# A change to a kernel

A Trainium2 kernel in raw Bass. Each change is traced through the code before it is run; then its result is given, and at the end why.

## The inputs

From the reference program:

~~~python
kernel_name = 'mk_gnn_resnorm_d4_gnn_r32_5c7e2c'
~~~

The reference program's inputs, by name, type and shape:

~~~text
x: float32 [3125, 96]
src: int32 [103125]
dst: int32 [103125]
edge_attr_96: float32 [103125, 96]
edge_weight: float32 [103125]
L0_gnn_weight: float32 [96, 96]
L0_gnn_bias: float32 [96]
L1_gnn_W1: float32 [96, 96]
L1_gnn_b1: float32 [96]
L1_gnn_W2: float32 [96, 96]
L1_gnn_b2: float32 [96]
L1_gnn_W3: float32 [96, 96]
L1_gnn_b3: float32 [96]
L2_gnn_W1: float32 [96, 96]
L2_gnn_b1: float32 [96]
L2_gnn_W2: float32 [96, 96]
L2_gnn_b2: float32 [96]
L2_gnn_gn1_w: float32 [96]
L2_gnn_gn1_b: float32 [96]
L2_gnn_gn1_a: float32 [96]
L2_gnn_gn2_w: float32 [96]
L2_gnn_gn2_b: float32 [96]
L2_gnn_gn2_a: float32 [96]
L3_gnn_Wq: float32 [96, 96]
L3_gnn_bq: float32 [96]
L3_gnn_Wk: float32 [96, 96]
L3_gnn_bk: float32 [96]
L3_gnn_We: float32 [96, 96]
L3_gnn_be: float32 [96]
L3_gnn_Wv: float32 [96, 96]
L3_gnn_bv: float32 [96]
~~~

## The kernel

This version passes the check below. Parts that the changes do not touch are left out, as marked.

~~~python
from contextlib import ExitStack
import numpy as np
import concourse.bass as bass
from concourse import mybir
F32 = mybir.dt.float32
BF16 = mybir.dt.bfloat16
I32 = mybir.dt.int32
ALU = mybir.AluOpType
ACT = mybir.ActivationFunctionType
AX = mybir.AxisListType
P = 128
HALF_P = P // 2
N = 3125
D = 96
E = 103125
HEADS = 8
HD = D // HEADS
NT = -(-N // P)
NPAD = NT * P
LAST = N - (NT - 1) * P
COLS = 3136
BANK = 512
# ... lines 23 to 25 left out
PB = 5
G = 8
NG = -(-E // (P * G))
ET = NG * G
EPAD = ET * P
# ... lines 31 to 36 left out
LANES = N // NT
# ... lines 38 to 43 left out
QPARTS = 3
Q_LANES = QPARTS * SPAN_Q
NQ = ET // Q4
SLOTS = 8
ROUNDS = NQ // SLOTS
ROWW = D + HEADS
# ... lines 50 to 56 left out
class Phase:
# ... lines 58 to 63 left out
    def sb(self, name, shape, dt=F32):
        return self.stack.enter_context(self.nc.sbuf_tensor(f"{self.name}_{name}", shape, dt))
    def ps(self, name, shape):
        return self.stack.enter_context(self.nc.psum_tensor(f"{self.name}_{name}", shape, F32))
    def sem(self, name):
        self.sems.append(self.nc.alloc_semaphore(f"{self.name}_{name}"))
        return self.sems[-1]
# ... lines 71 to 86 left out
def reaches(step, n):
    return not isinstance(step, int) or step >= n
def later(i, s, n):
    return i + (s + n) // SLOTS, (s + n) % SLOTS
def build_adjacency(nc, key, w_cols, src_flat, dst_flat, key_dram, dstf_dram, adj):
    ctx = ExitStack()
    with ctx:
        mem = Phase(nc, ctx, "build_adjacency")
# ... lines 95 to 106 left out
        before = mem.sb("before", [P, P], BF16)
# ... lines 108 to 129 left out
        block = ctx.enter_context(nc.Block())
        @block.sync
        def _(sp):
# ... lines 133 to 138 left out
            def load(g, s):
                keys = key_dram[bass.ds(g * (G * P), G * P)].partition_broadcast(P)
                sp.dma_start(keyrow[:, s, :], keys).then_inc(row_landed[s], 16)
# ... lines 142 to 150 left out
        def _(act):
            act.wait_ge(zero_ready, 1)
            zeros = zero[:, :].unsqueeze(1).broadcast_to((P, 2, COLS))
            rows = adj[0:DUMP, :].rearrange("(t p c) two -> t p (c two)", p=P, c=COLS)
            with act.Fori(0, NT) as t:
                act.dma_start(rows[bass.ds(t, 1)].squeeze(0).rearrange("p (a c) -> p a c", a=2),
                              zeros).then_inc(zeroed, 16)
            act.dma_start(adj[DUMP:CELLS, :].rearrange("(p a) two -> p (a two)", p=P),
                          zero[:, 0:4 * G]).then_inc(zeroed, 16)
# ... lines 160 to 271 left out
def layer_norm_stats(nc, dve, act_mem, x, mean, sd, var_ready, sd_ready, n):
    st, dif, var = act_mem
# ... lines 274 to 291 left out
        last = nc.vector.tensor_scalar(out[:, t, :], x[:, t, :], mean[:, t:t + 1], sd[:, t:t + 1], ALU.subtract, ALU.mult)
    return last
def first_pass(nc, x_nm, adj, adj_count, adj_weight, x, agg):
    ctx = ExitStack()
    with ctx:
        mem = Phase(nc, ctx, "first_pass")
# ... lines 298 to 314 left out
        block = ctx.enter_context(nc.Block())
# ... lines 316 to 319 left out
        def _(sp):
            sp.dma_start(x[:], x_nm).then_inc(loaded, 16)
            def load(t, s):
                sp.dma_start(pair[:, s], rows[bass.ds(t, 1)].squeeze(0)).then_inc(pair_landed[s], 16)
            def store(t, s):
                sp.wait_ge(counts_ready, t + 1)
                sp.dma_start(count_rows[bass.ds(t, 1)].squeeze(0), count[:, s]).then_inc(stored[s], 16)
                sp.wait_ge(weights_ready, t + 1)
                sp.dma_start(weight_rows[bass.ds(t, 1)].squeeze(0), weight[:, s]).then_inc(stored[s], 16)
# ... lines 329 to 407 left out
    ctx = ExitStack()
    with ctx:
        mem = Phase(nc, ctx, "add_edges")
# ... lines 411 to 455 left out
        block = ctx.enter_context(nc.Block())
# ... lines 457 to 495 left out
        def _(pool):
            nc.gpsimd.iota(iota_i[:], pattern=[[1, PLACES]], base=0, channel_multiplier=0).then_inc(iota_ready, 1)
            for b in range(NT - 2):
                pool.wait_ge(converted, b + 1)
                nc.gpsimd.memset(strip[:, 0, :, slot(b)], 0.0).then_inc(cleared, 1)
                pool.wait_ge(weights_stored[b % SLOTS_B], 16 * (b // SLOTS_B + 1))
                nc.gpsimd.memset(strip[:, 1, :, slot(b)], 0.0).then_inc(cleared, 1)
# ... lines 503 to 711 left out
def graph_layers(nc, w_blocks, c_blocks, weights, rows, columns, kvq_w, kvq_b, kv_dram, q3_dram, ident, ci, x, eps, last_stored):
# ... lines 713 to 716 left out
    CHUNKS = NT // PB
    D3 = 3 * D
    ctx = ExitStack()
    with ctx:
        mem = Phase(nc, ctx, "graph_layers")
# ... lines 722 to 747 left out
        st = mem.sb("st", [P, 6])
        mv = mem.sb("mv", [P, 2])
        sd = mem.sb("sd", [P, 1])
# ... lines 751 to 788 left out
        var_ready = mem.sem("var_ready")
        sd_ready = mem.sem("sd_ready")
# ... lines 791 to 804 left out
        out_ready = mem.sem("out_ready")
# ... lines 806 to 818 left out
        block = ctx.enter_context(nc.Block())
        L = LANES
# ... lines 821 to 830 left out
        def chunk(c):
            return slice(PB * c, PB * (c + 1))
# ... lines 833 to 835 left out
        def _(sp):
            c_rows = c_blocks[:, L + 1, :].rearrange("b (t c) -> t b c", c=P)[:, :, 0:L]
            def load(j):
                if count_job(j):
                    n, s = c_index(j), c_index(j) % C_SLOTS
                    if n >= C_SLOTS:
                        before = n - C_SLOTS if n - C_SLOTS < NT else n - C_SLOTS + 3 * NT
                        sp.wait_ge(acc_done, before + 1)
                    sp.dma_start(c_tab[s][:].rearrange("p t c -> p (t c)"), c_blocks[j % NT]).then_inc(c_landed[s], 16)
                else:
                    n, s = w_index(j), w_index(j) % W_SLOTS
                    if n >= W_SLOTS:
                        sp.wait_ge(acc_done, j - W_SLOTS + 1)
                    sp.dma_start(w_tab[s][:].rearrange("p t c -> p (t c)"), w_blocks[j % NT]).then_inc(w_landed[s], 16)
# ... lines 850 to 895 left out
        def _(act):
# ... lines 897 to 910 left out
            def deviation(b):
                act.wait_ge(var_ready, b + 1)
                nc.scalar.activation(sd[:], mv[:, 1:2], ACT.Sqrt, bias=eps[:, 0:1]).then_inc(sd_ready, 1)
# ... lines 914 to 927 left out
            for k in range(PASSES):
                for b in range(NT):
# ... lines 930 to 938 left out
                    if k == 0:
                        if b > 0:
                            deviation(b - 1)
                        if b == 2:
                            act.wait_ge(dis_max, 1)
                            nc.scalar.activation(dis[:], dis[:], ACT.Sqrt).then_inc(dis_sqrt, 1)
# ... lines 945 to 950 left out
                    elif k == 3:
                        act.wait_ge(var_ready, NT + b + 1)
                        nc.scalar.activation(sd[:], mv[:, 1:2], ACT.Sqrt, bias=eps[:, 0:1]).then_inc(sd_ready, 1)
# ... lines 954 to 958 left out
                if k > 3:
                    i = k - 4
                    act.wait_ge(gvar_ready, i + 1)
                    nc.scalar.activation(gs[:, 1:2], gs[:, 0:1], ACT.Sqrt, bias=eps[0:D, 1:2]).then_inc(gsd_ready, 1)
# ... lines 963 to 968 left out
                    for c in range(CHUNKS):
# ... lines 970 to 975 left out
                        else:
# ... lines 977 to 979 left out
                            nc.scalar.activation(sd5[:], var5[:], ACT.Sqrt, bias=eps[:, 0:1]).then_inc(sd5_ready, 1)
                            act.wait_ge(shift5_ready, c + 1)
                            for u in range(PB):
                                done = nc.scalar.activation(x[0:L, PB * c + u, :], y5[c % 2][0:L, u, :], ACT.Identity,
                                                            bias=shift5[0:L, u:u + 1], scale=sd5[0:L, u:u + 1])
                            done.then_inc(out_ready, 1)
# ... lines 986 to 990 left out
        def _(pe):
            def turned(j):
                if count_job(j):
# ... lines 994 to 996 left out
                    nc.tensor.transpose(turn[j % 2][0:D, 0:L], h[j % 2][0:L, :], ident[0:L, 0:L]).then_inc(h_turned, 1)
# ... lines 998 to 1013 left out
            def x_turn(j):
                if j // NT == 3:
# ... lines 1016 to 1019 left out
                    nc.tensor.transpose(turn[j % 2][0:D, 0:L], x[0:L, b, :], ident[0:L, 0:L]).then_inc(x_turned, 1)
            def main(j, t):
# ... lines 1022 to 1032 left out
                if b == 0:
                    if k == 0 and t % PB == 0:
                        pe.wait_ge(g3_ready, t // PB + 1)
                    if k == 4:
                        pe.wait_ge(g3_ready, CHUNKS + t + 1)
                    if k == 5 and t % PB == 0:
                        pe.wait_ge(g3_ready, CHUNKS + NT + t // PB + 1)
                return nc.tensor.matmul(acc[j % 2][:, 0:D3], c_tab[s][0:L, t, :], g3[0:L, t, :], start=t == 0, stop=t == NT - 1)
            pe.wait_ge(consts_ready, 1)
            for j in range(JOBS):
# ... lines 1043 to 1071 left out
                if b == NT - 1 and k > 3:
                    turned(j)
                    product(j)
                    def half(c):
                        pe.wait_ge(hT_ready, CHUNKS * (k - 3) + c + 1)
                        if c >= 2 and k == 4:
                            pe.wait_ge(rest_ready, CHUNKS + c - 1)
# ... lines 1079 to 1084 left out
                    def out_turn(c):
                        pe.wait_ge(out_ready, c + 1)
# ... lines 1087 to 1113 left out
        def _(dve):
# ... lines 1115 to 1118 left out
            def split(n, source):
                dve.wait_ge(piece_ready, 2 * n + 1)
                nc.vector.tensor_tensor(rest[n % 2][0:L], source, g3[0:L, chunk(n % CHUNKS), 0:D], ALU.subtract).then_inc(rest_ready, 1)
            def split_on(n):
                dve.wait_ge(piece_ready, 2 * n + 2)
                nc.vector.tensor_tensor(g3[0:L, chunk(n % CHUNKS), 2 * D:D3], rest[n % 2][0:L], g3[0:L, chunk(n % CHUNKS), D:2 * D],
                                        ALU.subtract).then_inc(g3_ready, 1)
# ... lines 1126 to 1133 left out
            dve.sem_inc(consts_ready, 1)
            def scaled(c):
                nc.vector.tensor_tensor(y5[c % 2][0:L], x[0:L, chunk(c), :], spread(ci, c), ALU.mult).then_inc(hT_ready, 1)
# ... lines 1137 to 1153 left out
            dve.sem_inc(cj_max, 1)
# ... lines 1155 to 1159 left out
            def sums(j):
# ... lines 1161 to 1170 left out
                else:
                    nc.vector.reduce_sum(h[j % 2][0:L], pieces, axis=AX.X).then_inc(sums_read, 1)
                    dve.drain()
                    dve.sem_inc(h_ready, 1)
            def normalise(j, n):
                b = j % NT
                a = y[j % 2]
                nc.vector.bn_stats(st[0:L], a[0:L])
                dve.drain()
                nc.vector.bn_aggr(mv[0:L], st[0:L])
                dve.drain()
                dve.sem_inc(var_ready, 1)
                dve.wait_ge(sd_ready, n + 1)
                nc.vector.reciprocal(sd[0:L], sd[0:L])
                dve.drain()
                nc.vector.tensor_scalar(x[0:L, b, :], a[0:L], mv[0:L, 0:1], sd[0:L], ALU.subtract, ALU.mult).then_inc(x_ready, 1)
            def finish(j):
# ... lines 1188 to 1210 left out
                nc.vector.tensor_tensor(g3[0:L, b, 2 * D:D3], z[0:L], g3[0:L, b, D:2 * D], ALU.subtract).then_inc(g3_ready, 1)
            def degrees():
# ... lines 1213 to 1219 left out
                dve.sem_inc(dis_max, 1)
# ... lines 1221 to 1225 left out
            def stats(j):
                dve.wait_ge(prod_copied, j - 4 * NT + 1)
                nc.vector.bn_stats(gst[:, j % NT, :], feat[(j // NT) % 2][:, nodes(j % NT)])
# ... lines 1229 to 1251 left out
            def residual(i, c):
                area = slice(c * PB * L, (c + 1) * PB * L)
                dve.wait_ge(relu_ready, CHUNKS * i + c + 1)
# ... lines 1255 to 1258 left out
            def layer_out(c):
                a = y5[c % 2]
                dve.wait_ge(hT_turned, CHUNKS + c + 1)
                nc.vector.tensor_tensor(a[0:L], rows_of(c), x[0:L, chunk(c), :], ALU.add).then_inc(turn_read, 1)
# ... lines 1263 to 1331 left out
def first_layer_out(nc, ws, biases, ident, adj_weight, x, agg, w_deg, eps):
    ctx = ExitStack()
    with ctx:
        mem = Phase(nc, ctx, "first_layer_out")
# ... lines 1336 to 1338 left out
        bias = mem.sb("bias0", [P, D])
# ... lines 1340 to 1344 left out
        stats = (mem.sb("st", [P, NT, 6]), mem.sb("dif", [P, NT]), mem.sb("var", [P, NT]))
        mean = mem.sb("mean", [P, NT])
        sd = mem.sb("sd", [P, NT])
# ... lines 1348 to 1362 left out
        var_ready = mem.sem("var_ready")
        sd_ready = mem.sem("sd_ready")
        block = ctx.enter_context(nc.Block())
        @block.sync
        def _(sp):
            sp.dma_start(w0[:], ws).then_inc(loaded, 16)
            sp.dma_start(bias[:], biases.partition_broadcast(P)).then_inc(loaded, 16)
            blocks = adj_weight.rearrange("n c -> (n c)")[0:(NT - 1) * (P * COLS + P)].rearrange("(t m) -> t m", t=NT - 1)
            whole = blocks[:, 0:P * COLS].rearrange("t (p c) -> p t c", p=P)[:, :, 0:P]
            rest = adj_weight[N - LAST:N, N - LAST:N]
            sp.dma_start(loop[:, 0:NT - 1, :], whole).then_inc(loop_landed, 16)
            sp.dma_start(loop[0:LAST, NT - 1, 0:LAST], rest).then_inc(loop_landed, 16)
            sp.wait_ge(loop_ready, 1)
            sp.dma_start(whole, loop[:, 0:NT - 1, :]).then_inc(loop_stored, 16)
            sp.dma_start(rest, loop[0:LAST, NT - 1, 0:LAST]).then_inc(loop_stored, 16)
            sp.wait_ge(loop_stored, 32)
        @block.scalar
        def _(act):
            act.wait_ge(xT_ps, 1)
            nc.scalar.copy(xT[:], acc[0:D, 0:NPAD]).then_inc(xT_ready, 1)
            act.wait_ge(cj_max, 1)
            nc.scalar.activation(cj[:], cj[:], ACT.Sqrt).then_inc(cj_sqrt, 1)
            act.wait_ge(var_ready, 1)
            nc.scalar.activation(sd[:], stats[2][:], ACT.Sqrt, bias=eps[:, 0:1]).then_inc(sd_ready, 1)
# ... lines 1387 to 1440 left out
def convolutions(nc, adj_count, adj_weight, weights, rows, columns, ident, x, w_deg, eps):
    W_PASSES, C_PASSES = 3, 2
    SLOTS = PB
    NG_READY = NT // PB
    ctx = ExitStack()
    with ctx:
        mem = Phase(nc, ctx, "convolutions")
# ... lines 1448 to 1459 left out
        stats = (mem.sb("st2", [P, NT, 6]), mem.sb("dif2", [P, NT]), mem.sb("var2", [P, NT]))
        mean = mem.sb("mean2", [P, NT])
        sd = mem.sb("sd2", [P, NT])
# ... lines 1463 to 1483 left out
        turned_ps = mem.sem("turned_ps")
        turned_read = mem.sem("turned_read")
        var_ready = mem.sem("var_ready")
        sd_ready = mem.sem("sd_ready")
        block = ctx.enter_context(nc.Block())
# ... lines 1489 to 1491 left out
        def _(sp):
# ... lines 1493 to 1496 left out
            for k in range(8):
                sp.dma_start(cols[:, k:k + 1], columns[k].unsqueeze(1)).then_inc(loaded, 16)
            def load(k, i, j):
                tile = tables[k].rearrange("(t p) c -> t p c", p=P)[bass.ds(SLOTS * i + j, 1)].squeeze(0)
                sp.dma_start(table[:, j, 0:N], tile[:, 0:N]).then_inc(table_landed[j], 16)
# ... lines 1502 to 1509 left out
        def _(act):
            act.wait_ge(dis_max, 1)
            nc.scalar.activation(dis[:], dis[:], ACT.Sqrt).then_inc(dis_sqrt, 1)
            for k in range(PASSES):
                def hand_over(i):
                    act.wait_ge(g_ready, NG_READY * k + i + 1)
                    for j in range(SLOTS):
                        if not (k == 0 and isinstance(i, int)):
                            act.wait_ge(tiles_done, k * NT + SLOTS * i + j - SLOTS + 1)
                        nc.scalar.copy(lhs[j][:], g[:, bass.ds(SLOTS * i + j, 1), :].squeeze(1)).then_inc(lhs_ready, 1)
# ... lines 1520 to 1524 left out
                if k >= W_PASSES:
                    n = k - W_PASSES
                    act.wait_ge(gvar_ready, n + 1)
                    nc.scalar.activation(gs[:, 1:2], gs[:, 0:1], ACT.Sqrt, bias=eps[0:D, 1:2]).then_inc(gsd_ready, 1)
# ... lines 1529 to 1532 left out
                if k in (W_PASSES - 1, PASSES - 1):
                    act.wait_ge(var_ready, 1 if k < W_PASSES else 2)
                    nc.scalar.activation(sd[:], stats[2][:], ACT.Sqrt, bias=eps[:, 0:1]).then_inc(sd_ready, 1)
        @block.tensor
        def _(pe):
# ... lines 1538 to 1540 left out
            for k in range(PASSES):
                if products:
                    pe.wait_ge(product_read, min(products, W_PASSES))
                if turns:
                    pe.wait_ge(turned_read, turns)
# ... lines 1546 to 1568 left out
                if k == W_PASSES - 1:
# ... lines 1570 to 1573 left out
                    last.then_inc(turned_ps, 1)
                    turns += 1
                if k >= W_PASSES:
# ... lines 1577 to 1581 left out
                    last.then_inc(turned_ps, 1)
                    turns += 1
        @block.vector
        def _(dve):
# ... lines 1586 to 1592 left out
            dve.sem_inc(set_up, 1)
# ... lines 1594 to 1600 left out
            for k in range(PASSES):
                dve.wait_ge(sums_ready, k + 1)
                nc.vector.tensor_copy(agg[:, HALF:N], acc[0:D, HALF:N]).then_inc(agg_ready, 1)
                if k < W_PASSES:
# ... lines 1605 to 1629 left out
                    if k == W_PASSES - 1:
# ... lines 1631 to 1633 left out
                        dve.wait_ge(turned_ps, 1)
                        nc.vector.tensor_copy(xT[:], acc[0:D, 0:NPAD]).then_inc(turned_read, 1)
# ... lines 1636 to 1667 left out
                if n == 0:
                    nc.vector.tensor_copy(xT[:, 0:N], agg[:, 0:N])
                    dve.wait_ge(turned_ps, 2)
                    nc.vector.tensor_copy(by_bank(g), node_major(acc)).then_inc(turned_read, 1)
                    dve.drain()
                    dve.sem_inc(g_ready, NG_READY)
                else:
                    dve.wait_ge(turned_ps, 3)
                    nc.vector.tensor_copy(by_bank(tmp), node_major(acc)).then_inc(turned_read, 1)
# ... lines 1677 to 1681 left out
def examine_edges(nc, src_i, dst_i, dst_cols, src_cols, dst_flat, dstf_dram, key, dst_f, rel, minus_node, first_node, is_sorted, ident, eps):
    ctx = ExitStack()
    with ctx:
        mem = Phase(nc, ctx, "examine_edges")
# ... lines 1686 to 1709 left out
        block = ctx.enter_context(nc.Block())
        @block.sync
        def _(sp):
            sp.dma_start(dst_i[:], dst_cols).then_inc(loaded, 16)
            sp.dma_start(src_i[:], src_cols).then_inc(loaded, 16)
            sp.dma_start(fdst_i[:], dst_flat).then_inc(flat_loaded, 16)
            sp.wait_ge(flat_ready, 1)
            sp.dma_start(dstf_dram.rearrange("(p a) -> p a", p=P), fdst[:]).then_inc(flat_stored, 16)
            sp.wait_ge(flat_stored, 16)
        @block.gpsimd
        def _(pool):
            nc.gpsimd.iota(lane_i[:], pattern=[[1, 1]], base=0, channel_multiplier=1).then_inc(lane_ready, 1)
            nc.gpsimd.iota(block_i[:], pattern=[[LANES, NT + 2], [0, 2 * ROUND]], base=-LANES, channel_multiplier=0)
            nc.gpsimd.memset(ident[:], 0.0)
            pool.drain()
            nc.gpsimd.affine_select(out=ident[:], in_=ident[:], compare_op=ALU.not_equal, fill=1.0, base=0,
                                    pattern=[[-1, P]], channel_multiplier=1).then_inc(consts_ready, 1)
        @block.tensor
        def _(pe):
            pe.wait_ge(dst_ready, 1)
            nc.tensor.matmul(ps_first[:, 0:BANK], ones[0:1, :], dst_f[0:1, 0:BANK], start=True, stop=True)
            nc.tensor.matmul(ps_first[:, BANK:ET], ones[0:1, :], dst_f[0:1, BANK:ET], start=True, stop=True).then_inc(first_ps, 1)
            pe.wait_ge(outside_ready, 1)
            nc.tensor.matmul(ps_out[:], ones[:, 0:1], outside[:], start=True, stop=True).then_inc(out_ps, 1)
# ... lines 1734 to 1784 left out
def attention_tables(nc, kvq_w, kvq_b, kv_dram, q_dram, ident, x):
    ctx = ExitStack()
    with ctx:
        mem = Phase(nc, ctx, "attention_tables")
# ... lines 1789 to 1800 left out
        block = ctx.enter_context(nc.Block())
        H = 4 * BANK // P
        @block.sync
        def _(sp):
            sp.dma_start(wkvq[0:D, :], kvq_w).then_inc(loaded, 16)
            sp.dma_start(wkvq[D:D + 1, :], kvq_b).then_inc(loaded, 16)
            sp.wait_ge(ones_ready, 1)
            sp.dma_start(q_dram[NPAD:Q_ROWS, :], zero[:]).then_inc(tables_stored, 16)
            sp.wait_ge(kvq_read[0], NT // 2 + 1)
            sp.wait_ge(kvq_read[1], NT // 2)
            sp.dma_start(kv_dram.rearrange("(t p) c -> p t c", p=P), kvq[:, :, 0:2 * D]).then_inc(tables_stored, 16)
            sp.dma_start(q_dram[0:NPAD, :].rearrange("(t p) c -> p t c", p=P), kvq[:, :, 2 * D:3 * D]).then_inc(tables_stored, 16)
            sp.wait_ge(tables_stored, 48)
        @block.scalar
        def _(act):
            act.wait_ge(xT_ps, 1)
            nc.scalar.copy(xT[0:D, 0:H * P], acc[0:D, 0:H * P]).then_inc(xT_ready, 1)
            act.wait_ge(xT_ps, 2)
            nc.scalar.copy(xT[0:D, H * P:NPAD], acc[0:D, 0:NPAD - H * P]).then_inc(xT_ready, 1)
            for t in range(0, NT, 2):
                act.wait_ge(kvq_ps, t + 1)
                at = (t % 4) * BANK
                nc.scalar.copy(kvq[:, t, :], acc[:, at:at + 3 * D]).then_inc(kvq_read[0], 1)
        @block.tensor
        def _(pe):
            for t in range(NT):
# ... lines 1827 to 1830 left out
                last = nc.tensor.transpose(acc[0:D, at:at + P], x[:, t, :], ident[:])
# ... lines 1832 to 1835 left out
            for t in range(NT):
                if t >= 4:
                    pe.wait_ge(kvq_read[t % 2], t // 2 - 1)
                at = (t % 4) * BANK
                nc.tensor.matmul(acc[:, at:at + 3 * D], xT[:, t * P:(t + 1) * P], wkvq[:], start=True, stop=True).then_inc(kvq_ps, 1)
        @block.vector
        def _(dve):
            nc.vector.memset(zero[:], 0.0)
            nc.vector.memset(xT[D:D + 1, :], 1.0).then_inc(ones_ready, 1)
            for t in range(1, NT, 2):
# ... lines 1846 to 1852 stand in the diff
        iota_i = mem.sb("viota_i", [P, SPAN_Q], I32)
        iota = mem.sb("viota", [P, SPAN_Q])
        wes = mem.sb("vwe", [D + 1, D])
        attr = mem.sb("vattr", [D + 1, SLOTS, Q4 * P])
# ... lines 1857 to 1861 left out
        one = mem.sb("one", [P, 1])
        src4 = [mem.sb(f"vsrc4_{s}", [P, Q4], I32) for s in range(SLOTS)]
        kv = [mem.sb(f"vkv{s}", [P, Q4, 2 * D]) for s in range(SLOTS)]
        prod = mem.sb("vprod", [P, Q4, D])
# ... lines 1866 to 1875 stand in the diff
        one_ready = mem.sem("one_ready")
        edges_landed = [mem.sem(f"edges_landed{s}") for s in range(SLOTS)]
        src_ready = mem.sem("src_ready")
        kv_landed = [mem.sem(f"kv_landed{s}") for s in range(SLOTS)]
# ... lines 1880 to 1883 left out
        clip_ready = mem.sem("clip_ready")
        exp_ready = mem.sem("exp_ready")
        msg_ready = mem.sem("msg_ready")
        sums_ready = mem.sem("sums_ready")
# ... lines 1888 to 1895 stand in the diff
            sp.dma_start(wes[:], we).then_inc(loaded, 16)
            sp.wait_ge(ones_ready, 1)
            q3_rows = q3_dram.rearrange("n (k c) -> (n k) c", k=QPARTS)
            def load(i, s):
                q = SLOTS * i + s
                if reaches(q, SLOTS):
                    sp.wait_ge(far_ready, q - SLOTS + 1)
                    sp.wait_ge(eq_ready, q - SLOTS + 1)
                sp.dma_start(attr[0:D, s, :], attr_T[:, bass.ds(q * (Q4 * P), Q4 * P)]).then_inc(edges_landed[s], 16)
# ... lines 1905 to 1917 stand in the diff
            def gather(i, s):
                q = SLOTS * i + s
                pool.wait_ge(src_ready, q + 1)
                if reaches(q, SLOTS):
                    pool.wait_ge(msg_ready, q - SLOTS + 1)
                pool.sem_inc(past_waits, 1)
                for k in range(Q4):
                    nc.gpsimd.indirect_dma_start(
                        out=kv[s][:, k, :], out_offset=None, in_=kv_dram,
                        in_offset=bass.IndirectOffsetOnAxis(ap=src4[s][:, k:k + 1], axis=0)).then_inc(kv_landed[s], 16)
            for s in range(SLOTS):
                gather(0, s)
            with pool.Fori(1, ROUNDS) as i:
                for s in range(SLOTS):
                    gather(i, s)
            for s in range(NQ - SLOTS * ROUNDS):
                gather(ROUNDS, s)
        @block.scalar
        def _(act):
            def indices(i, s):
                q = SLOTS * i + s
                if reaches(q, SLOTS):
                    act.wait_ge(kv_landed[s], 16 * Q4 * i)
                nc.scalar.activation(src4[s][:], src_i[:, bass.ds(q * Q4, Q4)], ACT.Copy).then_inc(src_ready, 1)
            def turned_hot(i, s):
                q = SLOTS * i + s
                act.wait_ge(edges_landed[s], 48 * (i + 1))
                nc.scalar.activation(far[s % 2][:], drow[:, s, :], ACT.Abs, bias=minus_node[0:Q_LANES, bass.ds(q, 1)]).then_inc(far_ready, 1)
                act.wait_ge(far_ready, q + 1)
                if reaches(q, SLOTS):
                    act.wait_ge(eq_ready, q - SLOTS + 1)
                nc.scalar.activation(hot_T[s][:].rearrange("p k e -> p (k e)"), far[s % 2][:], ACT.Relu, scale=-1.0,
                                     bias=one[0:Q_LANES]).then_inc(hot_T_ready, 1)
            def weigh(i, s):
# ... lines 1952 to 1957 stand in the diff
            turned_hot(0, 0)
            turned_hot(0, 1)
            for s in range(SLOTS):
                weigh(0, s)
                indices(1, s)
                turned_hot(*later(0, s, 2))
            with act.Fori(1, ROUNDS - 1) as i:
# ... lines 1965 to 1979 stand in the diff
            def edges(i, s):
                q = SLOTS * i + s
                pe.wait_ge(edges_landed[s], 48 * (i + 1))
                pe.wait_ge(hot_T_ready, q + 1)
                if reaches(q, 2):
# ... lines 1985 to 1990 left out
            def add_up(i, s):
                q = SLOTS * i + s
                pe.wait_ge(msg_ready, q + 1)
                pe.wait_ge(hot_ready, q + 1)
                if reaches(q, 2):
                    pe.wait_ge(sums_added, q - 1)
# ... lines 1997 to 2022 stand in the diff
            nc.vector.memset(attr[D:D + 1, :, :], 1.0).then_inc(ones_ready, 1)
            nc.vector.memset(sums_T[:], 0.0)
            dve.wait_ge(iota_ready, 1)
            nc.vector.tensor_copy(iota[:], iota_i[:])
            dve.drain()
            def prepare(i, s):
                q = SLOTS * i + s
                if reaches(q, SLOTS):
                    dve.wait_ge(sums_ready, q - SLOTS + 1)
                nc.vector.tensor_tensor(hot[s][:], iota[:].unsqueeze(1).broadcast_to((P, Q4, SPAN_Q)),
                                        rel[:, bass.ds(q * Q4, Q4)].unsqueeze(2).broadcast_to((P, Q4, SPAN_Q)),
                                        ALU.is_equal).then_inc(hot_ready, 1)
            def attend(i, s):
# ... lines 2036 to 2042 left out
                nc.vector.reduce_sum(score[:].rearrange("p k h -> p (k h)"), prod[:].rearrange("p k (h c) -> p (k h) c", c=HD), axis=AX.X)
                dve.drain()
                nc.vector.tensor_scalar(score[:], score[:], CLIP, -CLIP, ALU.min, ALU.max).then_inc(clip_ready, 1)
            def weigh(i, s):
                dve.wait_ge(exp_ready, SLOTS * i + s + 1)
                nc.vector.tensor_tensor(msg[s][:, :, 0:D].rearrange("p k (h c) -> p k h c", c=HD),
                                        kv[s][:, :, D:2 * D].rearrange("p k (h c) -> p k h c", c=HD),
                                        msg[s][:, :, D:ROWW].unsqueeze(3).broadcast_to((P, Q4, HEADS, HD)),
                                        ALU.mult).then_inc(msg_ready, 1)
            def add(i, s):
                q = SLOTS * i + s
# ... lines 2054 to 2059 stand in the diff
                attend(0, s)
                prepare(*later(0, s, 2))
# ... lines 2062 to 2082 stand in the diff
        mem = Phase(nc, ctx, "attention_general")
        dstf = mem.sb("adstf", [P, ET])
        dst_off = mem.sb("adst_off", [P, ET])
        dump_i = mem.sb("adump_i", [P, 1], I32)
        dump = mem.sb("adump", [P, 1])
        before = mem.sb("abefore", [P, P])
        zero = mem.sb("azero", [P, 26 * ROWW])
# ... lines 2090 to 2102 left out
        score = mem.sb("score", [P, Q4, HEADS])
        msg = [mem.sb(f"msg{s}", [P, Q4, ROWW]) for s in range(2)]
        pay = [mem.sb(f"apay{s}", [P, Q4, ROWW]) for s in range(2)]
# ... lines 2106 to 2125 left out
        block = ctx.enter_context(nc.Block())
        CLIP = 5.0 * float(np.sqrt(np.float32(HD)))
        @block.sync
        def _(sp):
            sp.dma_start(wes[:], we).then_inc(loaded, 16)
            sp.wait_ge(attr_ones, 1)
            def load(q, s, first=False):
                if not first:
                    sp.wait_ge(prep_ready, q - 1)
                    sp.wait_ge(e_ready, q - 1)
                sp.dma_start(attr[0:D, s, :], attr_T[:, bass.ds(q * (Q4 * P), Q4 * P)]).then_inc(edges_landed[s], 16)
                sp.dma_start(drow[:, s, :], dstf_dram[bass.ds(q * (Q4 * P), Q4 * P)].partition_broadcast(P)).then_inc(edges_landed[s], 16)
# ... lines 2138 to 2142 left out
            for k in range(Q4):
                sp.wait_ge(row_landed[k], 16 * NQ)
# ... lines 2145 to 2147 left out
        def _(pool):
# ... lines 2149 to 2165 left out
            def scatter(q, s, k):
# ... lines 2167 to 2170 left out
                pool.sem_inc(past_waits, 1)
# ... lines 2172 to 2175 left out
            def step(q, s, first=False):
                pool.wait_ge(prep_ready, q + 1)
                if not first:
                    pool.wait_ge(msg_ready, q - 1)
                pool.sem_inc(past_waits, 1)
                for k in range(Q4):
                    gather(q, s, k)
                    if not isinstance(q, int) or q > 0:
                        if k == 0:
                            pool.wait_ge(pay_ready, q)
                        scatter(q - 1, 1 - s, k)
# ... lines 2187 to 2191 left out
            pool.wait_ge(pay_ready, NQ)
# ... lines 2193 to 2195 left out
        def _(act):
# ... lines 2197 to 2199 left out
            def step(q, s, first=False):
                act.wait_ge(clip_ready, q + 1)
                nc.scalar.activation(msg[s][:, :, D:ROWW], score[:], ACT.Exp, scale=1.0 / float(np.sqrt(np.float32(HD)))).then_inc(exp_ready, 1)
                act.wait_ge(sums_ready, q + 1)
                if not first:
                    for k in range(Q4):
                        act.wait_ge(row_landed[k], 16 * (q - 1))
                nc.scalar.copy(pay[s][:], ps_m[s][:]).then_inc(pay_ready, 1)
# ... lines 2208 to 2300 left out
def attention_out(nc, total, x, eps, out):
    ctx = ExitStack()
    with ctx:
        mem = Phase(nc, ctx, "attention_out")
        stats = (mem.sb("st3", [P, NT, 6]), mem.sb("dif3", [P, NT]), mem.sb("var3", [P, NT]))
        mean = mem.sb("mean3", [P, NT])
        sd = mem.sb("sd3", [P, NT])
        z = mem.sb("z", [P, NT, HEADS])
        res = mem.sb("res", [P, NT, D])
        result = mem.sb("result", [P, NT, D])
        var_ready = mem.sem("var_ready")
        sd_ready = mem.sem("sd_ready")
        out_ready = mem.sem("out_ready")
        out_stored = mem.sem("out_stored")
        block = ctx.enter_context(nc.Block())
        @block.sync
        def _(sp):
            sp.wait_ge(out_ready, 1)
            sp.dma_start(out[0:(NT - 1) * P, :].rearrange("(t p) d -> p t d", p=P), result[:, 0:NT - 1, :]).then_inc(out_stored, 16)
            sp.dma_start(out[(NT - 1) * P:N, :], result[0:LAST, NT - 1, :]).then_inc(out_stored, 16)
            sp.wait_ge(out_stored, 32)
        @block.scalar
        def _(act):
            act.wait_ge(var_ready, 1)
            nc.scalar.activation(sd[:], stats[2][:], ACT.Sqrt, bias=eps[:, 0:1]).then_inc(sd_ready, 1)
        @block.vector
        def _(dve):
            nc.vector.tensor_scalar(z[:], total[:, :, D:ROWW], 1e-6, None, ALU.add)
            dve.drain()
            nc.vector.reciprocal(z[:], z[:])
            dve.drain()
            nc.vector.tensor_tensor(res[:].rearrange("p t (h c) -> p t h c", c=HD),
                                    total[:, :, 0:D].rearrange("p t (h c) -> p t h c", c=HD),
                                    z[:].unsqueeze(3).broadcast_to((P, NT, HEADS, HD)), ALU.mult)
            dve.drain()
# ... lines 2336 to 2413 stand in the diff
    adj = dram("adj", [CELLS, 2])
    adj_count = dram("adj_count", [NPAD, COLS])
    adj_weight = dram("adj_weight", [NPAD, COLS])
    key_dram = dram("key_dram", [EPAD])
    dstf_dram = dram("dstf_dram", [EPAD])
    kv_dram = dram("kv_dram", [NPAD, 2 * D])
    q_dram = dram("q_dram", [Q_ROWS, D])
    sums_dram = [dram(f"sums_dram{i}", [ACC_ROWS, ROWW]) for i in range(NACC)]
    q3_dram = nc.dram_tensor("q3_dram", [N + P, QPARTS * D], BF16).ap()
    w_blocks = dram("w_blocks", [NT, P, NT * LANES])
    c_blocks = nc.dram_tensor("c_blocks", [NT, P, NT * P], BF16).ap()
    columns = [a[f"L2_gnn_{k}"] for k in ("b1", "gn1_w", "gn1_b", "gn1_a", "b2", "gn2_w", "gn2_b", "gn2_a")]
    with (
        nc.sbuf_tensor("ident", [P, P], F32) as ident,
        nc.sbuf_tensor("eps", [P, 2], F32) as eps,
        nc.sbuf_tensor("src_i", [P, ET], I32) as src_i,
        nc.sbuf_tensor("dst_i", [P, ET], I32) as dst_i,
        nc.sbuf_tensor("rel", [P, ET], F32) as rel,
        nc.sbuf_tensor("minus_node", [P, NQ], F32) as minus_node,
        nc.sbuf_tensor("first_node", [1, NQ], I32) as first_node,
        nc.sbuf_tensor("is_sorted", [1, 1], I32) as is_sorted,
        nc.sbuf_tensor("key", [P, ET], F32) as key,
        nc.sbuf_tensor("dst_f", [P, ET], F32) as dst_f,
        nc.sbuf_tensor("ci", [P, NT], F32) as ci,
    ):
        examine_edges(nc, src_i, dst_i, a["dst_cols"], a["src_cols"], a["dst_flat"], dstf_dram, key, dst_f, rel, minus_node, first_node, is_sorted,
                      ident, eps)
        in_order = nc.values_load(is_sorted[0:1, 0:1], min_val=0, max_val=1)
        with nc.If(in_order == 1):
            with nc.sbuf_tensor("x", [P, NT, D], F32) as x:
                last_stored = nc.alloc_semaphore("last_stored")
                add_edges(nc, src_i, key, dst_f, a["w_cols"], a["x_lanes"], ident, ci, x, w_blocks, c_blocks, last_stored)
                graph_layers(nc, w_blocks, c_blocks,
# ... lines 2447 to 2456 stand in the diff
                nc.sbuf_tensor("x_all", [P, NT, D], F32) as x,
                nc.sbuf_tensor("w_deg", [P, NT], F32) as w_deg,
            ):
                with nc.sbuf_tensor("agg", [P, NPAD], F32) as agg:
                    first_pass(nc, a["x_nm"], adj, adj_count, adj_weight, x, agg)
                    first_layer_out(nc, a["L0_gnn_weight"], a["L0_gnn_bias"], ident, adj_weight, x, agg, w_deg, eps)
                convolutions(nc, adj_count, adj_weight,
                             [a[k] for k in ("L1_gnn_W1", "L1_gnn_W2", "L1_gnn_W3", "L2_gnn_W1", "L2_gnn_W2")],
                             [a[k] for k in ("L1_gnn_b1", "L1_gnn_b2", "L1_gnn_b3")], columns, ident, x, w_deg, eps)
                attention_tables(nc, a["kvq_w"], a["kvq_b"], kv_dram, q_dram, ident, x)
                with nc.sbuf_tensor("total_all", [P, NT, ROWW], F32) as total:
                    attention_general(nc, a["attr_T"], a["we"], src_i, dst_i, dstf_dram, kv_dram, q_dram, sums_dram, total)
                    attention_out(nc, total, x, eps, a["out"])
def kernel(**inputs):
# ... lines 2471 to 2506 left out
    result = run_bass_kernel_spmd(nc, [{f"in_{k}": v for k, v in arrays.items()}], core_ids=[0])
    return result.results[0]["out_x"]
~~~

## The check

Each version is built for the chip and then run in the instruction-level simulator with its race detector on. The run must end, and the outputs must be finite and agree with the reference within bounds. A version can fail by a data race, a semaphore race, a deadlock, NaN or inf, wrong values, a read of memory that it has not written, or a refusal by the build. The simulator fills memory that was never written with NaN and refuses most reads of bytes that still belong to an earlier tile.

## Change 1, to the kernel above

~~~diff
--- before.py
+++ after.py
@@ -1846,7 +1846,7 @@
                 dve.wait_ge(kvq_ps, t + 1)
                 at = (t % 4) * BANK
                 nc.vector.tensor_copy(kvq[:, t, :], acc[:, at:at + 3 * D]).then_inc(kvq_read[1], 1)
-def attention_windowed(nc, attr_T, we, src_i, rel, minus_node, first_node, dstf_dram, kv_dram, q3_dram, ident, total):
+def attention_windowed(nc, attr_T, we, src_i, rel, minus_node, first_node, dstf_dram, kv_dram, q3_dram, ident, x, eps, out):
     ctx = ExitStack()
     with ctx:
         mem = Phase(nc, ctx, "attention_windowed")
@@ -1866,10 +1866,17 @@
         score = mem.sb("vscore", [P, Q4, HEADS])
         msg = [mem.sb(f"vmsg{s}", [P, Q4, ROWW]) for s in range(SLOTS)]
         sums_T = mem.sb("sums_T", [ROWW, Q_ROWS])
+        tile_T = mem.sb("tile_T", [ROWW, LANES])
+        z = mem.sb("z", [P, HEADS])
+        res = mem.sb("res", [P, D])
+        st = mem.sb("st", [P, 6])
+        mv = mem.sb("mv", [P, 2])
+        sd = mem.sb("sd", [P, 1])
+        result = mem.sb("result", [P, 2, D])
         ps_e = [mem.ps(f"vps_e{s}", [P, Q4, D]) for s in range(2)]
         ps_q = [mem.ps(f"vps_q{s}", [P, Q4, D]) for s in range(2)]
         ps_s = [mem.ps(f"vps_s{s}", [ROWW, SPAN_Q]) for s in range(2)]
-        ps_t = mem.ps("vps_t", [P, 2, BANK])
+        ps_o = mem.ps("vps_o", [P, BANK])
         loaded = mem.sem("loaded")
         iota_ready = mem.sem("iota_ready")
         ones_ready = mem.sem("ones_ready")
@@ -1888,8 +1895,15 @@
         sums_added = mem.sem("sums_added")
         turned_ps = mem.sem("turned_ps")
         turned_read = mem.sem("turned_read")
+        tile_ready = mem.sem("tile_ready")
+        var_ready = mem.sem("var_ready")
+        sd_ready = mem.sem("sd_ready")
+        out_ready = mem.sem("out_ready")
+        out_stored = [mem.sem(f"out_stored{k}") for k in range(2)]
         past_waits = mem.sem("past_waits")
         block = ctx.enter_context(nc.Block())
+        L = LANES
+        HALF_SLOTS = SLOTS // 2
         CLIP = 5.0 * float(np.sqrt(np.float32(HD)))
         @block.sync
         def _(sp):
@@ -1905,13 +1919,23 @@
                 sp.dma_start(drow[:, s, :], dstf_dram[bass.ds(q * (Q4 * P), Q4 * P)].partition_broadcast(Q_LANES)).then_inc(edges_landed[s], 16)
                 at = sp.value_load(first_node[0:1, bass.ds(q, 1)], min_val=0, max_val=N)
                 sp.dma_start(q_rows[:, s, :], q3_rows[bass.ds(at * QPARTS, Q_LANES), :]).then_inc(edges_landed[s], 16)
-            for s in range(SLOTS):
-                load(0, s)
-            with sp.Fori(1, ROUNDS) as i:
+            def store(t, half):
+                sp.wait_ge(out_ready, t + 1)
+                sp.dma_start(out[bass.ds(t * L, L), :], result[0:L, half, :]).then_inc(out_stored[half], 16)
+            for i in range(3):
                 for s in range(SLOTS):
                     load(i, s)
+            with sp.Fori(0, (ROUNDS - 3) // 2) as h:
+                for half in range(2):
+                    store(2 * h + half, half)
+                    for s in range(SLOTS):
+                        load(2 * h + (half + 3), s)
             for s in range(NQ - SLOTS * ROUNDS):
                 load(ROUNDS, s)
+            for t in range(ROUNDS - 3, NT):
+                store(t, t % 2)
+            for half in range(2):
+                sp.wait_ge(out_stored[half], 16 * (1 + (NT + 1 - half) // 2))
         @block.gpsimd
         def _(pool):
             nc.gpsimd.iota(iota_i[:], pattern=[[1, SPAN_Q]], base=0, channel_multiplier=0).then_inc(iota_ready, 1)
@@ -1952,6 +1976,14 @@
                 act.wait_ge(clip_ready, SLOTS * i + s + 1)
                 nc.scalar.activation(msg[s][:, :, D:ROWW], score[:], ACT.Exp,
                                      scale=1.0 / float(np.sqrt(np.float32(HD)))).then_inc(exp_ready, 1)
+            def deviation(t):
+                act.wait_ge(var_ready, t + 1)
+                nc.scalar.activation(sd[0:L], mv[0:L, 1:2], ACT.Sqrt, bias=eps[0:L, 0:1]).then_inc(sd_ready, 1)
+            def take_tile(t, groups):
+                act.wait_ge(sums_added, groups)
+                if reaches(t, 1):
+                    act.wait_ge(turned_ps, t)
+                nc.scalar.activation(tile_T[:], sums_T[:, bass.ds(t * L, L)], ACT.Copy).then_inc(tile_ready, 1)
             for s in range(SLOTS):
                 indices(0, s)
             act.wait_ge(one_ready, 1)
@@ -1965,15 +1997,25 @@
                 for s in range(SLOTS):
                     weigh(i, s)
                     indices(i + 1, s)
+                    if s == HALF_SLOTS:
+                        take_tile(i - 1, SLOTS * i + HALF_SLOTS)
+                    if s == SLOTS - 1:
+                        deviation(i - 1)
                     turned_hot(*later(i, s, 2))
             for s in range(SLOTS):
                 weigh(ROUNDS - 1, s)
                 if SLOTS * ROUNDS + s < NQ:
                     indices(ROUNDS, s)
+                if s == HALF_SLOTS:
+                    take_tile(ROUNDS - 2, SLOTS * (ROUNDS - 1) + HALF_SLOTS)
+                if s == SLOTS - 1:
+                    deviation(ROUNDS - 2)
                 if SLOTS * (ROUNDS - 1) + s + 2 < NQ:
                     turned_hot(*later(ROUNDS - 1, s, 2))
             for s in range(NQ - SLOTS * ROUNDS):
                 weigh(ROUNDS, s)
+            take_tile(NT - 1, NQ)
+            deviation(NT - 1)
         @block.tensor
         def _(pe):
             pe.wait_ge(loaded, 16)
@@ -1997,26 +2039,29 @@
                 for k in range(Q4):
                     last = nc.tensor.matmul(ps_s[s % 2][:], msg[s][:, k, :], hot[s][:, k, :], start=k == 0, stop=k == Q4 - 1)
                 last.then_inc(sums_ready, 1)
+            def turn_sums(t):
+                pe.wait_ge(tile_ready, t + 1)
+                if reaches(t, 1):
+                    pe.wait_ge(turned_read, t)
+                nc.tensor.transpose(ps_o[0:L, 0:ROWW], tile_T[:], ident[0:ROWW, 0:ROWW]).then_inc(turned_ps, 1)
             edges(0, 0)
             for s in range(SLOTS):
                 edges(*later(0, s, 1))
                 add_up(0, s)
-            with pe.Fori(1, ROUNDS) as i:
+            def round_of(i):
                 for s in range(SLOTS):
                     edges(*later(i, s, 1))
+                    if s == HALF_SLOTS + 1:
+                        turn_sums(i - 1)
                     add_up(i, s)
+            round_of(1)
+            with pe.Fori(2, ROUNDS) as i:
+                round_of(i)
             for s in range(NQ - SLOTS * ROUNDS):
                 if SLOTS * ROUNDS + s + 1 < NQ:
                     edges(ROUNDS, s + 1)
                 add_up(ROUNDS, s)
-            pe.wait_ge(sums_added, NQ)
-            for n, t in enumerate(range(0, NT, 4)):
-                if n >= 2:
-                    pe.wait_ge(turned_read, n - 1)
-                for u in range(t, min(t + 4, NT)):
-                    last = nc.tensor.transpose(ps_t[0:LANES, n % 2, (u - t) * ROWW:(u - t + 1) * ROWW], sums_T[:, u * LANES:(u + 1) * LANES],
-                                               ident[0:ROWW, 0:ROWW])
-                last.then_inc(turned_ps, 1)
+            turn_sums(NT - 1)
         @block.vector
         def _(dve):
             nc.vector.memset(one[:], 1.0).then_inc(one_ready, 1)
@@ -2054,6 +2099,30 @@
                 at = dve.value_load(first_node[0:1, bass.ds(q, 1)], min_val=0, max_val=N)
                 dve.wait_ge(sums_ready, q + 1)
                 nc.vector.tensor_tensor(sums_T[:, bass.ds(at, SPAN_Q)], sums_T[:, bass.ds(at, SPAN_Q)], ps_s[s % 2][:], ALU.add).then_inc(sums_added, 1)
+            def divide(t, h, half):
+                dve.wait_ge(turned_ps, t + 1)
+                nc.vector.tensor_scalar(z[0:L], ps_o[0:L, D:ROWW], 1e-6, None, ALU.add)
+                dve.drain()
+                nc.vector.reciprocal(z[0:L], z[0:L])
+                dve.drain()
+                nc.vector.tensor_tensor(res[0:L].rearrange("p (h c) -> p h c", c=HD), ps_o[0:L, 0:D].rearrange("p (h c) -> p h c", c=HD),
+                                        z[0:L].unsqueeze(2).broadcast_to((L, HEADS, HD)), ALU.mult).then_inc(turned_read, 1)
+                dve.wait_ge(turned_read, t + 1)
+                nc.vector.tensor_tensor(res[0:L], x[0:L, bass.ds(t, 1), :].squeeze(1), res[0:L], ALU.add)
+                dve.drain()
+                nc.vector.bn_stats(st[0:L], res[0:L])
+            def variance(t, h, half):
+                dve.drain()
+                nc.vector.bn_aggr(mv[0:L], st[0:L]).then_inc(var_ready, 1)
+            def normalise(t, h, half):
+                dve.wait_ge(sd_ready, t + 1)
+                nc.vector.reciprocal(sd[0:L], sd[0:L])
+                dve.drain()
+                dve.wait_ge(out_stored[half], 16 * (h + 1))
+                nc.vector.tensor_scalar(result[0:L, half, :], res[0:L], mv[0:L, 0:1], sd[0:L], ALU.subtract, ALU.mult).then_inc(out_ready, 1)
+            out_steps = (divide, variance, normalise)
+            for half in range(2):
+                dve.sem_inc(out_stored[half], 16)
             prepare(0, 0)
             prepare(0, 1)
             for s in range(SLOTS):
@@ -2062,21 +2131,24 @@
                 if s > 0:
                     add(0, s - 1)
                 weigh(0, s)
-            with dve.Fori(1, ROUNDS) as i:
+            def round_of(i, h, half):
                 for s in range(SLOTS):
                     attend(i, s)
                     prepare(*later(i, s, 2))
                     add(*later(i, s, -1))
                     weigh(i, s)
+                    if s >= HALF_SLOTS + 1:
+                        out_steps[s - HALF_SLOTS - 1](i - 1, h, half)
+            with dve.Fori(0, (ROUNDS - 1) // 2) as h:
+                for half in range(2):
+                    round_of(2 * h + (half + 1), h, half)
             for s in range(NQ - SLOTS * ROUNDS):
                 attend(ROUNDS, s)
                 add(*later(ROUNDS, s, -1))
                 weigh(ROUNDS, s)
             add(*later(ROUNDS, NQ - SLOTS * ROUNDS, -1))
-            for n, t in enumerate(range(0, NT, 4)):
-                m = min(4, NT - t)
-                dve.wait_ge(turned_ps, n + 1)
-                nc.vector.tensor_copy(total[0:LANES, t:t + m, :].rearrange("p t c -> p (t c)"), ps_t[0:LANES, n % 2, 0:m * ROWW]).then_inc(turned_read, 1)
+            for step in out_steps:
+                step(NT - 1, (NT - 1) // 2, (NT - 1) % 2)
 def attention_general(nc, attr_T, we, src_i, dst_i, dstf_dram, kv_dram, q_dram, sums_dram, total):
     ctx = ExitStack()
     with ctx:
@@ -2336,78 +2408,6 @@
             nc.vector.tensor_tensor(x[:], x[:], res[:], ALU.add)
             dve.drain()
             layer_norm(nc, dve, stats, x, result, mean, sd, var_ready, sd_ready, 1).then_inc(out_ready, 1)
-def attention_out_lanes(nc, total, x, eps, out):
-    L = LANES
-    ctx = ExitStack()
-    with ctx:
-        mem = Phase(nc, ctx, "attention_out_lanes")
-        st = mem.sb("st", [P, NT, 6])
-        mean = mem.sb("mean", [P, NT])
-        dif = mem.sb("dif", [P, NT])
-        var = mem.sb("var", [P, NT])
-        sd = mem.sb("sd", [P, NT])
-        z = mem.sb("z", [P, NT, HEADS])
-        res = mem.sb("res", [P, NT, D])
-        result = mem.sb("result", [P, NT, D])
-        var_ready = mem.sem("var_ready")
-        sd_ready = mem.sem("sd_ready")
-        out_ready = mem.sem("out_ready")
-        out_stored = mem.sem("out_stored")
-        block = ctx.enter_context(nc.Block())
-        CHUNKS = NT // PB
-        def chunk(c):
-            return slice(PB * c, PB * (c + 1))
-        @block.sync
-        def _(sp):
-            for c in range(CHUNKS):
-                sp.wait_ge(out_ready, c + 1)
-                sp.dma_start(out[PB * c * L:PB * (c + 1) * L, :].rearrange("(t p) d -> p t d", p=L), result[0:L, chunk(c), :]).then_inc(out_stored, 16)
-            sp.wait_ge(out_stored, 16 * CHUNKS)
-        @block.scalar
-        def _(act):
-            for c in range(CHUNKS):
-                act.wait_ge(var_ready, c + 1)
-                nc.scalar.activation(sd[0:L, chunk(c)], var[0:L, chunk(c)], ACT.Sqrt, bias=eps[0:L, 0:1]).then_inc(sd_ready, 1)
-        @block.vector
-        def _(dve):
-            def stats(c):
-                s = chunk(c)
-                nc.vector.tensor_tensor(res[0:L, s, :].rearrange("p t (h c) -> p t h c", c=HD),
-                                        total[0:L, s, 0:D].rearrange("p t (h c) -> p t h c", c=HD),
-                                        z[0:L, s, :].unsqueeze(3).broadcast_to((L, PB, HEADS, HD)), ALU.mult)
-                dve.drain()
-                nc.vector.tensor_tensor(res[0:L, s, :], x[0:L, s, :], res[0:L, s, :], ALU.add)
-                dve.drain()
-                for t in range(PB * c, PB * (c + 1)):
-                    nc.vector.bn_stats(st[0:L, t, :], res[0:L, t, :])
-                dve.drain()
-                nc.vector.tensor_tensor(mean[0:L, s], st[0:L, s, 1], st[0:L, s, 4], ALU.add)
-                nc.vector.tensor_tensor(dif[0:L, s], st[0:L, s, 1], st[0:L, s, 4], ALU.subtract)
-                nc.vector.tensor_tensor(var[0:L, s], st[0:L, s, 2], st[0:L, s, 5], ALU.add)
-                dve.drain()
-                nc.vector.tensor_scalar(mean[0:L, s], mean[0:L, s], 0.5, None, ALU.mult)
-                nc.vector.tensor_tensor(dif[0:L, s], dif[0:L, s], dif[0:L, s], ALU.mult)
-                nc.vector.tensor_scalar(var[0:L, s], var[0:L, s], 1.0 / D, None, ALU.mult)
-                dve.drain()
-                nc.vector.scalar_tensor_tensor(var[0:L, s], dif[0:L, s], 0.25, var[0:L, s], ALU.mult, ALU.add).then_inc(var_ready, 1)
-            def normalise(c):
-                s = chunk(c)
-                dve.wait_ge(sd_ready, c + 1)
-                nc.vector.reciprocal(sd[0:L, s], sd[0:L, s])
-                dve.drain()
-                for t in range(PB * c, PB * (c + 1)):
-                    last = nc.vector.tensor_scalar(result[0:L, t, :], res[0:L, t, :], mean[0:L, t:t + 1], sd[0:L, t:t + 1],
-                                                   ALU.subtract, ALU.mult)
-                last.then_inc(out_ready, 1)
-            nc.vector.tensor_scalar(z[0:L], total[0:L, :, D:ROWW], 1e-6, None, ALU.add)
-            dve.drain()
-            nc.vector.reciprocal(z[0:L], z[0:L])
-            dve.drain()
-            stats(0)
-            for c in range(CHUNKS):
-                if c + 1 < CHUNKS:
-                    stats(c + 1)
-                normalise(c)
 def build(nc, a):
     def dram(name, shape):
         return nc.dram_tensor(name, shape, F32).ap()
@@ -2447,10 +2447,8 @@
                              [a[k] for k in ("L0_gnn_weight", "L1_gnn_W1", "L1_gnn_W2", "L1_gnn_W3", "L2_gnn_W1", "L2_gnn_W2")],
                              [a[k] for k in ("L0_gnn_bias", "L1_gnn_b1", "L1_gnn_b2", "L1_gnn_b3")], columns, a["kvq_w"], a["kvq_b"],
                              kv_dram, q3_dram, ident, ci, x, eps, last_stored)
-                with nc.sbuf_tensor("total", [P, NT, ROWW], F32) as total:
-                    attention_windowed(nc, a["attr_T"], a["we"], src_i, rel, minus_node, first_node, dstf_dram, kv_dram, q3_dram,
-                                       ident, total)
-                    attention_out_lanes(nc, total, x, eps, a["out"])
+                attention_windowed(nc, a["attr_T"], a["we"], src_i, rel, minus_node, first_node, dstf_dram, kv_dram, q3_dram,
+                                   ident, x, eps, a["out"])
         with nc.Else():
             build_adjacency(nc, key, a["w_cols"], a["src_flat"], a["dst_flat"], key_dram, dstf_dram, adj)
             with (
~~~

### Trace

1. Hunks, in order.
 - Signature: `total` goes; `x, eps, out` come in.
 - Buffers: `tile_T`, `z`, `res`, `st`, `mv`, `sd`, `result` (two halves) added; two-bank `ps_t` becomes one-bank `ps_o`.
 - Semaphores: `tile_ready`, `var_ready`, `sd_ready`, `out_ready`, two `out_stored`; constants `L`, `HALF_SLOTS`.
 - SP: three rounds of loads, then a loop of `store`/`load` pairs, a tail, final waits.
 - ACT: `deviation`, `take_tile` within each round and at the end.
 - PE: `turn_sums`, round 1 peeled, final transposes replaced.
 - DVE: `divide`, `variance`, `normalise`; loop unrolled by two; final copies replaced.
 - `attention_out_lanes` and the `total` allocation are removed; the call is altered.

2. Numbers. NT = 25, LANES = 125, NG = ceil(103125/1024) = 101, ET = 808. The slice `bass.ds(q * Q4, Q4)` over ET columns with ROUNDS matching NT fits Q4 = 4, giving NQ = 202, ROUNDS = 25 and two leftover groups. Q4's own line is left out. A group holds 512 edges.

3. SP trip counts. Peeled loads cover rounds 0 to 2. `sp.Fori(0, (ROUNDS - 3) // 2)` has 11 trips: h=0 stores tiles 0, 1 and loads rounds 3, 4; h=5 stores 10, 11 and loads 13, 14; h=10 stores 20, 21 and loads 23, 24. The tail loads round 25 (two slots) and stores 22, 23, 24. Every round and tile occurs once.

4. DVE trip counts. `dve.Fori(0, (ROUNDS - 1) // 2)` has 12 trips, rounds 1 to 24, with `i - 1` = 2h+half = 0 to 23. The last call is tile 24, h=12, half 0. `out_steps[s - HALF_SLOTS - 1]` is indexed 0, 1, 2 at s = 5, 6, 7. ACT's loop handles tiles 0 to 22, its unrolled round tile 23, its end tile 24. PE takes 0 in `round_of(1)`, 1 to 23 in the loop, then 24. All agree.

5. Is tile t complete when ACT copies it? `act.wait_ge(sums_added, groups)` has groups = 8i+4 for tile i-1, nodes below 125i. The average is 103125/3125 = 33 edges per node, so on ordered edges those nodes need about 8.057i groups: 8.06 for i=1 against 12; 96.7 for i=12 against 100; 193.4 for i=24 against 196. Slack is over two groups, more than 1,000 edges. The exact degrees are in left-out input code; ordinary fluctuation around 33 stays far inside this slack. The final tile waits for all 202.

6. Does DVE write the tile while ACT reads it? The next add is q = 8i+4 at `sums_T[:, bass.ds(at, SPAN_Q)]`, where `at` is that group's first node. With 33 edges per node this is 186 against tile end 125 at i=1, 1551 against 1500 at i=12, 3041 against 3000 at i=24. The window starts beyond the tile and later windows move up, so the accesses are disjoint. The memset of `sums_T` precedes the adds on DVE with a drain between.

7. `tile_T` reuse. ACT waits `turned_ps` >= t before rewriting it; PE waits `tile_ready` >= t+1. For i=1 the ACT expression is 0, a wait that passes trivially, correct since no transpose has read it yet.

8. `ps_o` reuse. `turn_sums(t)` waits `turned_read` >= t, and that increment sits on `divide`'s last PSUM reader. DVE enters after `turned_ps` >= t+1. PE and DVE therefore never touch this bank together; the Trainium skill's PSUM page makes such an overlap an error for one bank and quadrant. Matmul groups use other tensors, and `turn_sums` sits between `edges` and `add_up`, not inside a group. Each of the tensors likely occupies its own bank; `ps_o` needs one fewer than `ps_t`.

9. Operands. The transpose takes `tile_T` [104, 125] with a 104-square identity to [125, 104] fp32, legal. `divide` reads only one PSUM tensor per instruction; `z` and `res` are SBUF. All partitions start at 0. Broadcasting z to (125, 8, 12) matches 96 columns. `bn_stats`/`bn_aggr` on six and two columns match the form in `graph_layers`.

10. DVE hazards. z is drained between its steps and before use. The first `res` write is followed by `dve.wait_ge(turned_read, t + 1)`, its own completion. Then a drain precedes `bn_stats`, and `variance` drains before `bn_aggr`. `normalise` waits `sd_ready`, which follows `var_ready`, so mv is finished; the reciprocal is drained. Could ACT overwrite `sd` while `normalise` still reads it? `deviation(t+1)` needs the next `bn_aggr`, issued after further drains. Could the next `bn_aggr` overwrite mv under ACT? `normalise(t)` has already waited for ACT's completion. These close.

11. Deadlock in a middle round i. DVE's add of 8i+3 comes at s=4, before its `weigh(i,4)` and after `attend(i,4)`; its matmul is `add_up(i,3)`, which needs only `weigh(i,3)`. ACT's `take_tile` at s=4 follows its own `weigh(i,4)`, so the exponent is not withheld. PE at s=5 first runs `edges(i,6)`; its `hot_T` comes from ACT at s=4 after the copy. PE then turns, and DVE's `divide` follows `weigh(i,5)`. `variance` at s=6 precedes `attend(i,7)`, whose clip ACT needs before `deviation`; `normalise` comes after DVE's `weigh(i,7)`. No cycle.

12. SP blocking. `store(t)` waits on round t+1's end and then admits loads for round t+3. ACT first needs round t+3 at s=6 of round t+2, so those loads can still arrive. For t=0, loads of round 2 are ahead of the store. At the end, `load(25, s)` needs only round 24's slots 0 and 1, before `store(22)`; `normalise(24)` waits for that store, with nothing back to it. Closed.

13. `out_stored`. DVE primes each with 16. `normalise` waits 16(h+1): for h=0 the priming; for h=1, 32, needs store(half) fully landed. The next store on that semaphore needs `out_ready` after this wait, so no two stores fill one count. Final targets are 16·14 for 13 stores and 16·13 for 12. The Trainium skill's DMA page says a DMA semaphore should be dedicated and 0 at first DMA use; the priming departs from that. Yet the priming is issued before the waits, and the first DMA is ordered behind it through `out_ready`, so each value has one meaning. Whether a tool enforces the rule is not shown.

14. Space and names. `total`, 10,400 bytes per partition, goes; the additions are about 1.8 KiB. `x` and `eps` are filled before this phase, and `ident` still serves. `value_load` calls in SP rise to 42 in the program text; register lifetime is not printed, a residual risk.

15. The riskiest access is ACT's read of `sums_T` beside running adds; `act.wait_ge(sums_added, groups)` with its four-group margin closes it. The primed DMA semaphore and register use remain small doubts. The forecast is a pass.

Verdict before the run: it passes the check (chance of passing: 80 in 100).

### Result

The version passed the check. It also gave the right result on a Trainium2 chip.

## Why change 1 passed

A near version failed with a semaphore race:

~~~text
SemaphoreRace: DVE (I-20399) waits for semaphore $137 attention_windowed_out_stored >= 48, which can be met by SP (I-18033) (incremented it to 48) and also by SP (I-18299) (incremented it to 64): on hardware the wait may pass after either.
~~~

From that version to this one (the hunks that bear on the fault; 4 others are left out):

~~~diff
--- before.py
+++ after.py
@@ -1900,5 +1900,5 @@
         sd_ready = mem.sem("sd_ready")
         out_ready = mem.sem("out_ready")
-        out_stored = mem.sem("out_stored")
+        out_stored = [mem.sem(f"out_stored{k}") for k in range(2)]
         past_waits = mem.sem("past_waits")
         block = ctx.enter_context(nc.Block())
@@ -1922,5 +1922,5 @@
             def store(t, half):
                 sp.wait_ge(out_ready, t + 1)
-                sp.dma_start(out[bass.ds(t * L, L), :], result[0:L, half, :]).then_inc(out_stored, 16)
+                sp.dma_start(out[bass.ds(t * L, L), :], result[0:L, half, :]).then_inc(out_stored[half], 16)
             for i in range(3):
                 for s in range(SLOTS):
@@ -1935,5 +1935,6 @@
             for t in range(ROUNDS - 3, NT):
                 store(t, t % 2)
-            sp.wait_ge(out_stored, 16 * (NT + 2))
+            for half in range(2):
+                sp.wait_ge(out_stored[half], 16 * (1 + (NT + 1 - half) // 2))
         @block.gpsimd
         def _(pool):
@@ -2111,15 +2112,16 @@
                 dve.drain()
                 nc.vector.bn_stats(st[0:L], res[0:L])
-            def variance(t, half):
+            def variance(t, h, half):
                 dve.drain()
                 nc.vector.bn_aggr(mv[0:L], st[0:L]).then_inc(var_ready, 1)
-            def normalise(t, half):
+            def normalise(t, h, half):
                 dve.wait_ge(sd_ready, t + 1)
                 nc.vector.reciprocal(sd[0:L], sd[0:L])
                 dve.drain()
-                dve.wait_ge(out_stored, 16 * (t + 1))
+                dve.wait_ge(out_stored[half], 16 * (h + 1))
                 nc.vector.tensor_scalar(result[0:L, half, :], res[0:L], mv[0:L, 0:1], sd[0:L], ALU.subtract, ALU.mult).then_inc(out_ready, 1)
             out_steps = (divide, variance, normalise)
-            dve.sem_inc(out_stored, 32)
+            for half in range(2):
+                dve.sem_inc(out_stored[half], 16)
             prepare(0, 0)
             prepare(0, 1)
~~~

The easiest place to break is reuse of `result`'s two halves. Before `normalise` overwrites a half, the store that last read it must have landed. `dve.wait_ge(out_stored[half], 16 * (h + 1))` checks this on a semaphore that, after DVE's priming by 16, only stores of that half increment. The next store of that half needs the `out_ready` given after this wait, so each semaphore has at most one store in flight and each count has one source.

The near version primed one `out_stored` with 32 and waited for `16 * (t + 1)`. `normalise(1)` then needed only the primed 32, so store 1 could start while store 0 was in flight. The message shows DVE waiting for 48, which SP can meet by the increment to 48 or the one to 64. The wait is tile 2's; the increments are likely stores 0 and 1.

The deciding rule is in the message, and the Trainium skill's DMA page agrees: with two DMAs in flight on one semaphore, the later one's early engine completions can fill a count meant for the earlier one alone, so where a wait must prove just one of them, each in-flight slot needs its own. The near version on a chip: not run.

The other risk, ACT copying `sums_T` while adds go on, is held by `act.wait_ge(sums_added, groups)`: at 33 edges per node, the next group begins above the tile.

The trace in hindsight. The forecast was right. Step 13 decided it: "no two stores fill one count" is exactly what the near version lacked.

Step 15's "four-group margin" is false: at the average of 33 edges the slack is about 3.94 groups at i=1 and falls to about 2.64 at i=24 (196 against 193.36), as step 5 found. Step 14's "about 1.8 KiB" is 1,720 bytes, 1.68 KiB. Step 11's "needs only `weigh(i,3)`" is too narrow: `add_up` also waits for `hot_ready` and `sums_added`, which earlier DVE steps have already met, so its conclusion stands.

The result settles step 13's doubt over priming a DMA semaphore, and step 14's over registers for 42 `value_load` calls, for this kernel in the simulator and on the chip. Step 2's Q4 and step 5's even degrees rested on left-out lines; step 8's bank placement was a guess.

To carry over. When stores from alternating buffer halves are overlapped with compute, check that no two stores in flight share a completion semaphore on which a wait for less than their total can be met by either: give each half its own, and trace that its next store starts only after the wait on the previous one, or only after the previous one has landed.
